# A change to a kernel

A Trainium2 kernel in raw Bass. Each change is traced through the code before it is run; then its result is given, and at the end why.

## The inputs

From the reference program:

~~~python
kernel_name = 'mk_seq_preln_d2_jaxref_r4_3c6320'
~~~

The reference program's inputs, by name, type and shape:

~~~text
L0_attn_x: float32 [16, 512, 256]
L0_attn_Wq: float32 [256, 256]
L0_attn_bq: float32 [256]
L0_attn_Wk: float32 [256, 256]
L0_attn_Wv: float32 [256, 256]
L0_attn_bv: float32 [256]
L0_attn_Wo: float32 [256, 256]
L0_attn_bo: float32 [256]
L0_ffn_w1_w: float32 [1024, 256]
L0_ffn_w1_s: float32 [1024]
L0_ffn_w2_w: float32 [1024, 256]
L0_ffn_w2_s: float32 [1024]
L0_ffn_h1_w: float32 [1024, 1024]
L0_ffn_h1_s: float32 [1024]
L0_ffn_h2_w: float32 [1024, 1024]
L0_ffn_h2_s: float32 [1024]
L0_ffn_w3_w: float32 [256, 1024]
L0_ffn_w3_s: float32 [256]
L1_attn_w_q: float32 [256, 256]
L1_attn_b_q: float32 [256]
L1_attn_w_k: float32 [256, 256]
L1_attn_b_k: float32 [256]
L1_attn_w_v: float32 [256, 256]
L1_attn_b_v: float32 [256]
L1_attn_w_out: float32 [256, 256]
L1_attn_b_out: float32 [256]
L1_ffn_weight: float32 [256, 256]
L1_ffn_aux_weight1: float32 [256, 256]
L1_ffn_aux_weight2: float32 [256, 256]
L1_ffn_bias: float32 [256]
~~~

## The kernel

This version passes the check below. Parts that the changes do not touch are left out, as marked.

~~~python
from collections import namedtuple
from contextlib import ExitStack
import numpy as np
import concourse.bass as bass
from concourse import mybir
F32 = mybir.dt.float32
F32R = mybir.dt.float32r
U16 = mybir.dt.uint16
I32 = mybir.dt.int32
ALU = mybir.AluOpType
ACT = mybir.ActivationFunctionType
AX = mybir.AxisListType
P = 128
D = 256
KD = D // P
HID = 1024
KH = HID // P
S = 512
NB = S // P
T = 16
HEAD = 16
HT = S // 2
HB = HT // P
PAIRS = KH // 2
SLOTS = 4
WHOLES = 2
# ... lines 27 to 43 stand in the diff
    "CST": STATS,
    "CNO": {"xn_ready": NB},
    "CQ": {"key_bias": 2},
    "CB": {"bias_added": 1},
    "DST": STATS,
# ... lines 49 to 59 left out
    "CP": {"att_fill": 1, "prob_hi_ready": 1},
    "CO": {"att_fill": 1, "inverse": 1},
    "CF": {"att_fill": 2, "tanh_done": 2, "out_ready": 1},
    "LT": {"att_fill": 2, "xt_hi_ready": 2},
# ... lines 64 to 70 stand in the diff
    "WIDE": {},
    "FA": {"att_fill": 1},
    "TA0": {},
    "TA1": {"fold_hi": 1},
    "TA2": {"fold_hi": 1},
# ... lines 76 to 80 left out
RING_OF = {"": "att_fill", "a": "att_fill", "p": "att_fill", "m": "att_fill", "n": "att_fill", "c": "att_fill", "d": "ffn_fill", "f": "ffn_fill"}
NOT_SEMAPHORES = {"ffn_fill", "att_fill", "a_tile"}
LATE = "ln_stats ln_pow xn_ready key_bias bias_added xt_hi_ready v_hi_ready z_hi_ready row_max exp_bias prob_hi_ready inverse tanh_done out_ready".split()
def own_name(name, who):
# ... lines 85 to 91 stand in the diff
    for word in plan.split():
        who, _, name = word.rpartition(":")
        kind = name.rstrip("0123456789")
        digits = name[len(kind):]
        steps.append((kind, int(digits) if digits else 0, who))
# ... lines 97 to 103 stand in the diff
    return [s for s in PLAN if s[2] in whose]
CHECKED = ["w12", "h1", "h2", "w3"]
def total(steps):
    out = {}
# ... lines 108 to 113 left out
class Counts:
    def __init__(self, start, rate=None, it=None):
        self.now, self.rate, self.it = dict(start), rate or {}, it
        self.seen = {}
    def value(self, name, k=0):
        v = self.now.get(name, 0) + k
        r = self.rate.get(name, 0)
        return v if self.it is None or not r else self.it * r + v
    def bank(self, ring, k):
        v = self.now.get(ring, 0) + k
        n, r = v // RING + 1, self.rate.get(ring, 0) // RING
        return v % RING, (n if self.it is None or not r else self.it * r + n)
    def ago(self, ring, kind, j, late=False):
        return self.seen[kind, j, late].get(ring, 0) - self.now.get(ring, 0)
# ... lines 128 to 133 left out
        other.seen = dict(self.seen)
        return other
STAGE_OF = {"AST": "A", "BST": "B", "CST": "C", "DST": "C", "ES": "E"}
def stage_of(step):
    return "E" if step[2] == "d" else STAGE_OF[step[0]]
def before(value):
# ... lines 140 to 146 stand in the diff
BODY = PLAN
END = steps_from("""
# ... lines 149 to 155 stand in the diff
    "FIRST": None,
    "BODY": None,
    "END": None,
}
# ... lines 160 to 174 left out
def build(nc, a):
    with ExitStack() as ctx:
# ... lines 177 to 186 left out
        w3 = sb("w3", [P, KH, D], F32R)
# ... lines 188 to 196 left out
        wf = hi_lo("wf", [P, KD, D])
# ... lines 198 to 202 left out
        bv_row, bo_row, s3_row, bout_row, fb_row, u_row = (rows[:, r, :] for r in range(6))
        ident = sb("ident", [P, P])
        ones = sb("ones", [P, P])
        head_mask = sb("head_mask", [P, P])
        x = sb("x", [P, SLOTS, NB, D])
        xn_b = sb("xn_b", [P, HB, D])
        half_hi = sb("half_hi", [P, KD, HT], F32R)
        half_lo = sb("half_lo", [P, KD, HT], F32R)
        act0_hi = sb("act0_hi", [P, KH, HT], F32R)
        squares_at = -(-nc.sbuf_base // 32) * 32
        act_hi = [act0_hi, sb("act1_hi", [P, KH, HT], F32R)]
# ... lines 214 to 216 left out
        whole = sb("whole", [P, WHOLES, 2, HT])
        w_tmp = xn_b
        xn = sb("xn", [P, NB, D])
        silu_q = xn[:].rearrange("p (k b) d -> p k (b d)", k=KD)
        xt = hi_lo("xt", [P, KD, S])
        qz_hi = sb("qz_hi", [P, KD, S], F32R)
# ... lines 223 to 228 stand in the diff
        staged_at = -(-nc.sbuf_base // 32) * 32
        staged = sb("staged", [P, 4, KD, D])
        values = [nc.alloc_sbuf_tensor_at("values_hi", [P, NB, D], F32R, offset=staged_at), m_parts[:].rearrange("p h k d -> p (h k) d")]
        prob_t = [nc.alloc_sbuf_tensor_at(f"prob_t_{part}", [P, NB, P], F32R, offset=staged_at + 4 * P * NB * n)
# ... lines 233 to 250 left out
        def late(name, shape, at, dt=F32R):
# ... lines 252 to 259 left out
        late_end = late("end", [P, NB, D], 9 * NB * D, F32)
        late_end_t = [late(f"end_t_{part}", [P, KD, S], (10 + n) * NB * D) for n, part in enumerate(("hi", "lo"))]
# ... lines 262 to 270 left out
        w_bounced = [[sem(f"{n}_bounced{half}") for half in range(2)] for n in CHECKED]
        w_loaded = [[sem(f"{n}_loaded{half}") for half in range(2)] for n in CHECKED]
# ... lines 273 to 286 left out
        def steps_of(part, steps, counts, slots, order):
            at = {}
# ... lines 289 to 291 left out
            for step, piece in order or [(step, "") for step in steps]:
                here = at[step][0] if piece == "a" else at[step].pop(0)
# ... lines 294 to 318 left out
        def wait(eng, which, value):
            if value is not None and not (isinstance(value, int) and value <= 0):
                eng.wait_ge(which, value)
# ... lines 322 to 328 left out
        def to_fill(eng, c, ring, k):
            b, n = c.bank(ring, k)
            wait(eng, taken[ring][b], before(n))
            return banks[ring][b], full[ring][b]
        def filled(eng, c, ring, k):
            b, n = c.bank(ring, k)
            eng.wait_ge(full[ring][b], n)
            return banks[ring][b], taken[ring][b]
        def wait_taken(eng, c, ring, k):
            b, n = c.bank(ring, k)
# ... lines 339 to 344 stand in the diff
            halves = checked[j // 10].bitcast(U16).rearrange("p (n h) -> p n h", h=2)[:, :, 0]
            piece = halves[:, j % 10 * LOOK:(j % 10 + 1) * LOOK]
            return piece[:, :SQUARED], piece[:, SQUARED:]
        row2 = lambda row: row[:, None, :].broadcast_to([P, 2, D])
# ... lines 349 to 354 left out
        def _(sp):
            sp.dma_start(x[:, 0], x_in[0]).then_inc(x_loaded[0], 16)
            sp.dma_start(raw_wkv[:, :, 0:D], km("wk0T")).then_inc(a_loaded, 16)
            sp.dma_start(raw_wkv[:, :, D:2 * D], km("wv0T")).then_inc(a_loaded, 16)
            sp.dma_start(raw_wq, km("wq0T")).then_inc(q_loaded, 16)
            sp.dma_start(rows[:, 0:5, :], a["rows"][None].broadcast_to([P, 5, D])).then_inc(small_loaded, 16)
# ... lines 361 to 367 left out
            def part_of(name, half):
                rows_of = a[name].shape[0]
                return slice(0, rows_of) if half is None else slice(half * rows_of // 2, (half + 1) * rows_of // 2)
            def bounce(layer, name, half=None):
                piece = part_of(name, half)
                sp.dma_start(a["scratch_" + name][piece], a[name][piece]).then_inc(w_bounced[layer][half or 0], 16)
            def land(layer, name, tile, half=None, sem_of=None):
                source = a["scratch_" + name][part_of(name, half)].rearrange("(k p) n -> p k n", p=P)
                sp.dma_start(tile.bitcast(F32), source).then_inc(w_loaded[layer][half or sem_of or 0], 16)
# ... lines 377 to 392 stand in the diff
            bounce(3, "w3T")
            sp.wait_ge(w_bounced[2][1], 16)
            land(2, "h2T", h2[:, KH // 2:], 1)
# ... lines 396 to 405 left out
            for t in range(T - SLOTS):
                sp.wait_ge(s["out_ready"], t + 1)
# ... lines 408 to 410 left out
            for t in range(T - SLOTS, T):
                if t == T - 1:
                    for b in range(NB):
                        sp.wait_ge(s["late_out_ready"], b + 1)
                        sp.dma_start(x_out[t][:, b], x[:, t % SLOTS, b]).then_inc(x_stored, 16)
                else:
                    sp.wait_ge(s["out_ready"], t + 1)
                    sp.dma_start(x_out[t], x[:, t % SLOTS]).then_inc(x_stored, 16)
            sp.wait_ge(x_stored, 16 * (T - 1 + NB))
        @block.gpsimd
        def _(pool):
            pool.memset(ident[:], 0.0).then_inc(consts, 1)
            pool.memset(head_mask[:], 1.0).then_inc(consts, 1)
            pool.memset(ones[:], 1.0).then_inc(consts, 1)
# ... lines 425 to 434 left out
            def add_bias(c, own, xs, bias_row):
                pool.wait_ge(small_loaded, 16 * 3)
                wait_apart(pool, s[own.own + "xn_ready"], c.value(own.own + "xn_ready"))
# ... lines 438 to 444 left out
            def part(step, c, slots):
                kind, j, who = step
                own = own_of[who]
                if kind == "ES":
# ... lines 449 to 458 stand in the diff
                    add_bias(c, own, x[:, slots[who]], bo_row if kind == "AB" else bout_row)
                elif kind == "U":
                    n = c.now.get("ffn_ready", 0)
                    pool.wait_ge(s["hi_ready"], c.value("hi_ready", 1))
                    blocks = slice(2 * j, 2 * j + 2)
                    pool.tensor_tensor(act_lo[0][:, blocks], whole[:, n % WHOLES], act_hi[0][:, blocks].bitcast(F32),
                                       ALU.subtract).then_inc(s["ffn_ready"], 1)
                elif kind == "CF":
                    for g in range(2):
                        wait_apart(pool, s[own.own + "tanh_done"], c.value(own.own + "tanh_done", g + 1))
                        xs = x[:, slots[who], 2 * g:2 * g + 2, :]
                        last = pool.tensor_tensor(xs, xs, own.kv_b[:, 2 * g:2 * g + 2, :], ALU.add)
                    last.then_inc(s[own.own + "out_ready"], 1)
            walk(part, POOL_ORDERS)
        @block.vector
        def _(dve):
# ... lines 475 to 488 left out
            def normalise(c, own, xs, out, stage, nb):
                dve.wait_ge(s[own.own + "ln_pow"], c.value(own.own + "ln_pow"))
                for b in range(nb):
                    dve.tensor_scalar(out[:, b, :], xs[:, b, :], mv_of[stage][:, b, 0:1],
                                      rstd_of[stage][:, b:b + 1], ALU.subtract, ALU.mult).then_inc(s[own.own + "xn_ready"], 1)
            def part(step, c, slots, share=""):
                kind, j, who = step
                own = own_of[who]
                if kind == "AST":
                    n = c.value("a_tile")
                    dve.wait_ge(x_loaded[n % SLOTS], 16 * (n // SLOTS + 1))
                    statistics(c, own, x[:, slots[who]], "A", NB, share)
                elif kind == "CST":
# ... lines 502 to 507 stand in the diff
                    dve.wait_ge(s[own.own + "xn_ready"], c.value(own.own + "xn_ready"))
                    for b in range(NB):
                        last = dve.tensor_tensor_reduce(own.kv_b[:, b, :], own.xn[:, b, :], u_row, 1.0, 0.0,
                                                        ALU.mult, ALU.add, own.cq[:, 0, b:b + 1])
# ... lines 512 to 519 left out
                elif kind == "ES":
                    b, n = c.bank(own.ring, c.ago(own.ring, "CO", j, True))
                    dve.wait_ge(taken[own.ring][b], n)
                    dve.bn_stats(st[:, j, :], x[:, slots[who], j, :]).then_inc(s["late_ln_stats"], 1)
# ... lines 524 to 528 left out
                elif kind == "EN":
                    dve.wait_ge(s["late_ln_pow"], c.value("late_ln_pow"))
                    dve.tensor_scalar(own.xn[:, j, :], x[:, slots[who], j, :], mv_of["E"][:, j, 0:1],
                                      rstd_of["E"][:, j:j + 1], ALU.subtract, ALU.mult).then_inc(s["late_xn_ready"], 1)
                elif kind == "ET":
                    bank, out = filled(dve, c, own.ring, 0)
                    dve.wait_ge(s["late_xt_hi_ready"], c.value("late_xt_hi_ready", 1))
# ... lines 536 to 543 stand in the diff
                        b, n = c.bank("att_fill", c.ago("att_fill", "AO", 0) + 1)
                        wait_apart(dve, taken["att_fill"][b], n)
                    statistics(c, own, xs[:, HB * j:HB * j + HB], "B", HB)
# ... lines 547 to 557 stand in the diff
                                c.value(own.own + "xn_ready", c.ago(own.own + "xn_ready", norm, 0, who == "d") + NB))
                    wait(dve, s["xt_lo_ready"], c.value("xt_lo_ready"))
                    for there in range(P // 2 if share == "b" else 0, P // 2 if share == "a" else P, SQ):
                        for here in range(0, P, SQ):
                            into = turned[there:there + SQ].rearrange("p k (b n) -> p b k n", b=NB)
# ... lines 563 to 567 left out
                elif kind == "TL":
                    for k in range(KD):
                        dve.wait_ge(s["xt_hi_ready"], c.value("xt_hi_ready", c.ago("xt_hi_ready", "T", 0) + k + 1))
                        dve.tensor_tensor(own.xt[1][:, k, :], turned[:, k, :], own.xt[0][:, k, :].bitcast(F32),
                                          ALU.subtract).then_inc(s["xt_lo_ready"], 1)
                elif kind == "BT":
# ... lines 574 to 579 stand in the diff
                    bank, out = filled(dve, c, "ffn_fill", 1)
                    wait(dve, s["ffn_ready"], c.value("ffn_ready", 1 - WHOLES))
                    for o in range(2):
                        last = dve.scalar_tensor_tensor(whole[:, n % WHOLES, o, :], two(bank)[:, o, :],
                                                        scales[:, 1, 2 * j + o:2 * j + o + 1],
                                                        gated[:, j % 2, o, :], ALU.mult, ALU.mult)
                    last.then_inc(out, 1)
                    wait_taken(dve, c, "ffn_fill", 1)
# ... lines 588 to 601 stand in the diff
                elif kind == "AKV":
                    if j == 0 and c.it is None:
                        dve.wait_ge(small_loaded, 16 * 3)
                    if j == 0:
                        wait(dve, s[own.own + "out_ready"], c.value(own.own + "out_ready"))
                    dve.wait_ge(s["k_silu"], c.value("k_silu", 1))
                    bank, out = filled(dve, c, "att_fill", 0)
                    dve.tensor_tensor(kv_b[:, j, :], bank[:, D:2 * D], bv_row, ALU.add).then_inc(out, 1)
                    dve.tensor_scalar(xn[:, j, :], xn[:, j, :], 1.0, None, ALU.add).then_inc(s["phik_ready"], 1)
                elif kind == "AQ":
                    for k in range(KD):
# ... lines 613 to 616 left out
                        dve.scalar_tensor_tensor(qz[1][:, k, :], silu_q[:, k, :], 1.0, qz[0][:, k, :].bitcast(F32),
                                                 ALU.add, ALU.subtract).then_inc(s["phiq_ready"], 1)
                elif kind == "SCALE":
                    dve.tensor_scalar(scaled_bq[:], cols[:, 0, :], HEAD ** -0.25, None, ALU.mult).then_inc(wide, 1)
                elif kind == "AS":
# ... lines 622 to 624 left out
                    dve.tensor_tensor(kv[:], four(bank)[:, 0:2, :], head_mask[:, None, :].broadcast_to([P, 2, P]),
                                      ALU.mult).then_inc(out, 1)
                elif kind == "AM":
                    bank, out = filled(dve, c, "att_fill", 0)
                    dve.wait_ge(s["m_hi_ready"], c.value("m_hi_ready", 1))
                    dve.tensor_tensor(m_sb[1], two(bank), m_sb[0].bitcast(F32), ALU.subtract).then_inc(out, 1)
                elif kind == "CZ":
                    for k in range(KD):
                        bank, out = filled(dve, c, own.ring, k)
                        dve.wait_ge(s[own.own + "z_hi_ready"], c.value(own.own + "z_hi_ready", k + 1))
                        dve.scalar_tensor_tensor(own.qz[1][:, k, :], bank[:], z_bias[:, k:k + 1],
                                                 own.qz[0][:, k, :].bitcast(F32), ALU.add, ALU.subtract).then_inc(out, 1)
                elif kind == "AO":
                    dve.wait_ge(s[own.own + "bias_added"], c.value(own.own + "bias_added"))
                    for g in range(2):
                        bank, out = filled(dve, c, "att_fill", g)
                        xs = x[:, slots[who], 2 * g:2 * g + 2, :]
                        dve.tensor_tensor(xs, two(bank), xs, ALU.add).then_inc(out, 1)
                elif kind == "CV":
                    for g in range(2):
                        bank, out = filled(dve, c, own.ring, g)
                        dve.wait_ge(s[own.own + "v_hi_ready"], c.value(own.own + "v_hi_ready", g + 1))
                        blocks = slice(2 * g, 2 * g + 2)
                        dve.tensor_tensor(own.values[1][:, blocks, :], two(bank), own.values[0][:, blocks, :].bitcast(F32),
                                          ALU.subtract).then_inc(out, 1)
# ... lines 650 to 654 left out
                elif kind == "CS":
                    bank, _ = filled(dve, c, own.ring, 0)
# ... lines 657 to 659 left out
                    dve.scalar_tensor_tensor(own.sm[:, 1, q], own.sm[:, 0, q], own.cq[:, 1, q], own.cq[:, 1, q],
                                             ALU.add, ALU.subtract).then_inc(s[own.own + "row_max"], 1)
# ... lines 662 to 664 left out
                elif kind == "CO":
# ... lines 666 to 671 left out
                    dve.scalar_tensor_tensor(xs, bank[:, 0:D], own.sm[:, 4, q], xs, ALU.mult, ALU.add).then_inc(out, 1)
                elif kind == "CF":
                    for g in range(2):
                        bank, out = filled(dve, c, own.ring, g)
                        dve.tensor_tensor(own.kv_b[:, 2 * g:2 * g + 2, :], two(bank), row2(fb_row), ALU.add).then_inc(out, 1)
# ... lines 677 to 687 left out
                elif kind in ("TA", "TAKE"):
                    def take_split(ring, k, dst, nth):
                        bank, out = filled(dve, c, ring, k)
                        dve.tensor_copy(dst[0][:], two(bank)).then_inc(s["fold_hi"], 1)
                        dve.wait_ge(s["fold_hi"], nth)
                        dve.tensor_tensor(dst[1][:], two(bank), dst[0][:].bitcast(F32), ALU.subtract).then_inc(out, 1)
                    if kind == "TA":
                        made = c.ago("ffn_fill", "FA", j)
                        if j == 0:
                            bank, out = filled(dve, c, "ffn_fill", made)
                            dve.tensor_copy(t1, two(bank)).then_inc(out, 1)
                        else:
                            take_split("ffn_fill", made, wz if j == 1 else wvo, j)
                    else:
# ... lines 702 to 706 left out
                        dve.tensor_tensor(bout_row, two(bank)[:, 0, :], bout_row, ALU.add).then_inc(out, 1)
# ... lines 708 to 712 left out
                elif kind == "CHECK":
                    bank, out = filled(dve, c, "att_fill", 0)
                    dve.tensor_reduce(flag[:, j:j + 1], bank[:, 0:2 * LOOKS[j]], AX.X, ALU.add).then_inc(out, 1)
                    if j == len(CHECKED) - 1:
                        wait_taken(dve, c, "att_fill", 0)
                        dve.tensor_reduce(flag[:, 4:5], flag[:, 0:4], AX.X, ALU.add).then_inc(all_checked, 1)
            walk(part, DVE_ORDERS)
        @block.scalar
        def _(act):
            def part(step, c, slots):
# ... lines 723 to 731 stand in the diff
                        act.activation(own.xt[0][:, k, :], turned[:, k, :], ACT.Copy)\
                           .then_inc(s[own.own + "xt_hi_ready"], 1)
# ... lines 734 to 739 stand in the diff
                    bank, out = filled(act, c, "ffn_fill", 0)
                    for o in range(2):
                        last = act.activation(gated[:, j % 2, o, :], two(bank)[:, o, :], ACT.Silu,
                                              scale=scales[:, 0, 2 * j + o:2 * j + o + 1])
                    last.then_inc(out, 1)
                elif kind in ("G", "H"):
                    n = c.now.get("ffn_ready", 0)
                    act.wait_ge(s["ffn_ready"], c.value("ffn_ready", 1 - WHOLES))
                    bank, out = filled(act, c, "ffn_fill", 0)
                    layer = 2 if kind == "G" else 3
                    for o in range(2):
# ... lines 751 to 756 stand in the diff
                       .then_inc(s["k_silu"], 1)
                elif kind == "AQ":
                    act.wait_ge(wide, 1)
                    for k in range(KD):
# ... lines 761 to 763 left out
                elif kind == "CV":
                    for g in range(2):
                        bank, _ = filled(act, c, own.ring, g)
                        act.activation(own.values[0][:, 2 * g:2 * g + 2, :], two(bank), ACT.Copy)\
                           .then_inc(s[own.own + "v_hi_ready"], 1)
                elif kind == "AM":
                    bank, _ = filled(act, c, "att_fill", 0)
                    act.activation(m_sb[0], two(bank), ACT.Copy).then_inc(s["m_hi_ready"], 1)
                elif kind == "CZ":
                    for k in range(KD):
                        bank, _ = filled(act, c, own.ring, k)
# ... lines 775 to 782 left out
                elif kind == "CP":
                    bank, _ = filled(act, c, own.ring, 0)
                    act.activation(own.prob_t[0][:], four(bank), ACT.Copy).then_inc(s[own.own + "prob_hi_ready"], 1)
                elif kind == "CF":
                    for g in range(2):
                        wait_taken(act, c, own.ring, g)
                        act.activation(own.kv_b[:, 2 * g:2 * g + 2, :], own.kv_b[:, 2 * g:2 * g + 2, :], ACT.Tanh)\
                           .then_inc(s[own.own + "tanh_done"], 1)
                elif kind == "ET":
                    bank, _ = filled(act, c, own.ring, 0)
# ... lines 793 to 800 stand in the diff
                    act.activation(early_squares[:] if j < 20 else late_squares[:, :SQUARED], low_halves(j)[0], ACT.Square,
                                   accum_out=lowsum[:, j // 10, 2 * (j % 10) + 1:2 * (j % 10) + 2])\
                       .then_inc(s["look_sum"], 1)
                elif kind == "PREP":
                    act.wait_ge(q_loaded if j else a_loaded, 16 * 2)
                    act.activation((wq if j else wkv)[0][:], raw_wq if j else raw_wkv, ACT.Copy).then_inc(s["split_hi"], 1)
            walk(part, ACT_ORDERS)
        @block.tensor
        def _(pe):
# ... lines 810 to 815 left out
            def pairs3(lhsT, rhs):
                return [(lhsT[0], rhs[0]), (lhsT[0], rhs[1]), (lhsT[1], rhs[0])]
            def product3(out, blocks):
                return product(out, [pair for lhsT, rhs in blocks for pair in pairs3(lhsT, rhs)])
            def of(parts, *index):
                return [part[(slice(None), *index)] for part in parts]
            def ffn_products(c, layer, emit):
# ... lines 823 to 825 left out
                if layer not in flags:
                    wait_taken(pe, c, "att_fill", c.ago("att_fill", "CHECK", layer))
                    flags[layer] = pe.value_load(flag[0:1, layer:layer + 1].bitcast(I32))
                with pe.If(flags[layer] == 0):
# ... lines 830 to 849 stand in the diff
                def emit(view):
                    for k in halves(piece, KH):
                        if j == 0 and k % 2 == 0:
                            pe.wait_ge(s["ffn_ready"], c.value("ffn_ready", k // 2 + 1 - PAIRS))
# ... lines 854 to 861 left out
                ffn_products(c, layer, emit)
            def part(step, c, slots, piece=""):
                kind, j, who = step
# ... lines 865 to 877 stand in the diff
                        pe.wait_ge(s[own.own + "xn_ready"], c.value(own.own + "xn_ready", c.ago(own.own + "xn_ready", "BNO", j) + b + 1))
                        for k in range(KD):
                            last = pe.transpose(two(bank)[:, k, b * P:(b + 1) * P],
                                                xn_b[:, b, k * P:(k + 1) * P], ident[:])
# ... lines 882 to 888 stand in the diff
                            for o in range(2):
                                cols_o = slice((2 * j + o) * P, (2 * j + o + 1) * P)
                                last = product(two(bank)[:, o, :],
                                               [(view(w12[:, which, k, cols_o]), view(moving[:, k, :]))
                                                for k in range(KD) for moving in (half_hi, half_lo)])
                            last.then_inc(done, 1)
                    ffn_products(c, 0, emit)
                elif kind == "G":
                    hidden(c, 1, h1, 0, j, piece)
# ... lines 898 to 919 stand in the diff
                    tok = slice(j * P, (j + 1) * P)
# ... lines 921 to 926 stand in the diff
                        bank, done = to_fill(pe, c, "att_fill", o)
                        out_o = slice(o * P, (o + 1) * P)
                        product3(bank[:], [(of(wq, k, out_o), of(xt, k, slice(None))) for k in range(KD)])\
# ... lines 930 to 938 left out
                elif kind == "AM":
                    wait_taken(pe, c, "att_fill", c.ago("att_fill", "AS", 0))
# ... lines 941 to 944 left out
                elif kind == "AO":
                    wait_taken(pe, c, "att_fill", c.ago("att_fill", "AM", 0))
                    pe.wait_ge(s["phiq_ready"], c.value("phiq_ready"))
                    for g in halves(piece, 2):
                        bank, done = to_fill(pe, c, "att_fill", g)
                        for b in range(2):
                            tok = slice((2 * g + b) * P, (2 * g + b + 1) * P)
                            last = product3(two(bank)[:, b, :],
# ... lines 953 to 960 stand in the diff
                            last = product3(two(bank)[:, b, :],
# ... lines 962 to 967 stand in the diff
                        product3(bank[:], [(of(wz, k, out_o), of(own.xt, k, slice(None))) for k in range(KD)])\
                            .then_inc(done, 1)
                elif kind == "CS":
                    if j == 0:
                        for k in range(KD):
                            wait_taken(pe, c, own.ring, c.ago(own.ring, "CZ", 0, who == "d") + k)
                    bank, done = to_fill(pe, c, own.ring, 0)
                    tok = slice(j * P, (j + 1) * P)
                    product3(bank[:], [(of(own.qz, k, tok), of(own.xt, k, slice(None))) for k in range(KD)])\
                        .then_inc(done, 1)
                elif kind == "CP":
                    wait_taken(pe, c, own.ring, c.ago(own.ring, "CS", j, who == "d"))
# ... lines 980 to 983 left out
                elif kind == "CO":
                    if j == 0:
                        for g in range(2):
                            wait_taken(pe, c, own.ring, c.ago(own.ring, "CV", 0, who == "d") + g)
                    wait_taken(pe, c, own.ring, c.ago(own.ring, "CP", j, who == "d"))
                    bank, done = to_fill(pe, c, own.ring, 0)
                    everything = slice(None)
# ... lines 991 to 998 stand in the diff
                            last = product3(two(bank)[:, b, :],
                                            [(of(own.xt, k, tok), of(wf, k, slice(None))) for k in range(KD)])
                        last.then_inc(done, 1)
                elif kind == "ET":
                    bank, done = to_fill(pe, c, own.ring, 0)
                    pe.wait_ge(s["late_xn_ready"], c.value("late_xn_ready", c.ago("late_xn_ready", "EN", j, True) + 1))
                    for k in range(KD):
# ... lines 1006 to 1016 stand in the diff
                    bank, done = to_fill(pe, c, "ffn_fill", 0)
                    for o in range(KD):
                        last = product(two(bank)[:, o, :],
                                       [(left[:, k, o * P:(o + 1) * P], right[:, k, :]) for k in range(KD)])
                    last.then_inc(done, 1)
                elif kind == "FOLD":
# ... lines 1023 to 1033 left out
                    wait_taken(pe, c, "ffn_fill", c.ago("ffn_fill", "FA", 0))
# ... lines 1035 to 1041 left out
                elif kind == "CHECK":
# ... lines 1043 to 1045 left out
                    product(bank[:, 0:2 * LOOKS[j]], [(ones[:], lowsum[:, j, 0:2 * LOOKS[j]])]).then_inc(done, 1)
# ... lines 1047 to 1086 left out
~~~

## The check

Each version is built for the chip and then run in the instruction-level simulator with its race detector on. The run must end, and the outputs must be finite and agree with the reference within bounds. A version can fail by a data race, a semaphore race, a deadlock, NaN or inf, wrong values, a read of memory that it has not written, or a refusal by the build. The simulator fills memory that was never written with NaN and refuses most reads of bytes that still belong to an earlier tile.

## Change 1, to the kernel above

~~~diff
--- before.py
+++ after.py
@@ -27,17 +27,20 @@
 RING = 4
 EPS = 1e-5
 LOOK = 2048
-SQUARED = 768
+SQUARED = 1024
 SQ = 32
 STATS = {"ln_stats": 3, "ln_pow": 1}
 ADDS = {
     "U": {"ffn_fill": 2, "hi_ready": 1, "ffn_ready": 1},
     "G": {"ffn_fill": 1, "hi_ready": 1, "ffn_ready": 1},
     "H": {"ffn_fill": 1, "hi_ready": 1, "ffn_ready": 1},
-    "W": {"ffn_fill": 1, "b_done": 1},
+    "W0": {"ffn_fill": 2, "b_done": 1},
+    "W1": {"ffn_fill": 1, "b_done": 1},
     "BST": STATS,
     "BNO": {"xn_ready": HB},
     "BT": {"ffn_fill": 1, "bt_hi": 1},
+    "NT": {"b_turned": 1, "bt_hi": 1},
+    "NTL": {"bt_lo": 1},
     "AST": {**STATS, "a_tile": 1},
     "ANO": {"xn_ready": NB},
     "AB": {"bias_added": 1},
@@ -64,7 +67,7 @@
     "ES": {**STATS},
     "EN": {"xn_ready": 1},
     "ET": {"att_fill": 1, "xt_hi_ready": 1},
-    "EF": {"att_fill": 1, "tanh_done": 1, "out_ready": 1},
+    "EF": {"att_fill": 1, "out_ready": 1},
     "WARM": {},
     "SCALE": {},
     "PREP": {"split_hi": 1, "split_lo": 1},
@@ -85,7 +88,7 @@
     return "late_" + name if who == "d" and name in LATE else name
 def added(step):
     kind, number, who = step
-    adds = ADDS[f"{kind}{number}" if kind == "TA" else kind]
+    adds = ADDS[f"{kind}{number}" if kind in ("TA", "W") else kind]
     return {RING_OF[who] if name == "att_fill" else own_name(name, who): n for name, n in adds.items()}
 def steps_from(plan):
     steps = []
@@ -97,7 +100,7 @@
     return steps
 PLAN = steps_from("""
     U0 c:CST U1 U2 U3 c:CNO G0 c:LT c:CB c:CQ G1 c:CV c:CZ G2 c:CS0 G3 c:CP0 c:CS1 c:CS2 c:CO0 c:CP1 c:CS3
-    H0 c:CO1 c:CP2 H1 c:CO2 BST1 c:CP3 BNO1 a:AST H2 c:CO3 c:DST H3 BT1 c:DNO W0 c:LT a:ANO U0 U1 c:CF a:T a:TL
+    H0 c:CO1 c:CP2 H1 c:CO2 BST1 c:CP3 BNO1 a:AST H2 c:CO3 c:DST H3 NT1 NTL1 c:DNO W0 c:LT a:ANO U0 U1 c:CF a:T a:TL
     U2 U3 a:AB a:AKV0 a:AKV1 a:AKV2 G0 a:AKV3 G1 G2 a:AS a:AQ a:AM G3 a:AO H0 H1 n:BST0 n:BNO0 H2 H3 n:BT0
     W1""")
 def only(*whose):
@@ -140,7 +143,7 @@
     return None if isinstance(value, int) and value <= 1 else value - 1
 FIRST = steps_from("""
     WARM24 p:AST p:ANO p:AB PREP0 p:LT p:AKV0 SCALE p:AKV1 p:AKV2 p:AKV3 PREP1 p:AS f:FA0 p:AQ a:AST f:FA1 p:AM f:FA2
-    f:TA0 p:AO a:ANO a:LT LOOK00 LOOK01 f:TA1 m:BST0 a:AKV0 a:AKV1 f:TA2 m:BNO0 WARM4 m:BT0 CHECK0
+    f:TA0 p:AO a:ANO a:LT LOOK00 LOOK01 f:TA1 m:BST0 a:AKV0 a:AKV1 f:TA2 m:BNO0 m:BT0 CHECK0
     U0 U1 U2 U3 LOOK10 a:AB LOOK11 a:AKV2 LOOK12 a:AKV3 LOOK13 CHECK1 a:AS a:AQ
     G0 a:AM G1 a:AO WIDE G2 LOOK20 LOOK21 FOLD0 TAKE0 G3 LOOK22 LOOK23 CHECK2 LOOK30
     H0 CHECK3 H1 BST1 BNO1 H2 H3 BT1 W0 U0 U1 U2 U3 G0 G1 G2 G3 H0 H1 n:BST0 n:BNO0 H2 H3 n:BT0 W1""")
@@ -149,7 +152,7 @@
     U0 U1 U2 U3 G0 G1 G2 G3 H0 H1 BST1 BNO1 H2 H3 BT1 W0 U0 U1 U2 U3 G0 G1 G2 G3 H0 H1 c:CST c:CNO H2 c:LT H3 c:CB W1
     d:CST c:CQ c:CV c:CZ d:CNO d:LT c:CS0 c:CS1 d:CB d:CQ d:CV c:CP0 c:CO0 d:CZ c:CP1 c:CO1 c:CS2 c:CS3
     d:CS0 d:CS1 c:CP2 c:CO2 c:CP3 c:CO3 d:CP0 d:CO0 c:DST d:CS2 d:CP1 d:ES0 d:CO1 d:EN0 c:DNO d:CS3 d:ET0 c:LT d:ES1 d:EN1
-    d:CP2 d:EF0 c:CF d:CO2 d:ET1 d:EF1 d:ES2 d:CP3 d:EN2 d:CO3 d:ET2 d:EF2 d:ES3 d:EN3 d:ET3 d:EF3""")
+    d:CP2 d:EF0 c:CF d:CO2 d:ET1 d:EF1 d:ES2 d:CP3 d:EN2 d:CO3 d:ES3 d:ET2 d:EF2 d:EN3 d:ET3 d:EF3""")
 def order_from(plan):
     return [(steps_from(word.rstrip("ab"))[0], word[len(word.rstrip("ab")):]) for word in plan.split()]
 PE_ORDERS = {
@@ -223,6 +226,7 @@
         turned_at = -(-nc.sbuf_base // 32) * 32
         qz = [qz_hi, sb("qz_lo", [P, KD, S], F32R)]
         turned = nc.alloc_sbuf_tensor_at("turned", [P, KD, S], F32, offset=turned_at)
+        turned_b = nc.alloc_sbuf_tensor_at("turned_b", [P, KD, HT], F32, offset=turned_at)
         kv_b = sb("kv_b", [P, NB, D])
         m_parts = sb("m_parts", [P, 2, KD, D], F32R)
         m_sb = [m_parts[:, 0], m_parts[:, 1]]
@@ -339,6 +343,8 @@
             eng.wait_ge(taken[ring][b], n)
         two = lambda bank: bank[:].rearrange("p (a n) -> p a n", a=2)
         four = lambda bank: bank[:].rearrange("p (a n) -> p a n", a=4)
+        by_block = lambda bank: bank[:].rearrange("p (b k n) -> p b k n", b=2, k=KD)
+        tokens_of = lambda xt, g: xt.rearrange("p k (g b n) -> p g b k n", g=2, b=2)[:, g]
         def landed(j):
             return w_loaded[j // 10][j % 10 * 2 // LOOKS[j // 10]]
         def low_halves(j):
@@ -377,16 +383,16 @@
             bounce(0, "w1T")
             bounce(0, "w2T")
             sp.dma_start(x[:, 1], x_in[1]).then_inc(x_loaded[1], 16)
+            bounce(1, "h1T", 0)
             sp.wait_ge(w_bounced[0][0], 16 * 2)
             land(0, "w1T", w12[:, 0])
             land(0, "w2T", w12[:, 1], None, 1)
-            bounce(1, "h1T", 0)
             bounce(1, "h1T", 1)
             sp.wait_ge(w_bounced[1][0], 16)
             land(1, "h1T", h1[:, :KH // 2], 0)
-            bounce(2, "h2T", 0)
             sp.wait_ge(w_bounced[1][1], 16)
             land(1, "h1T", h1[:, KH // 2:], 1)
+            bounce(2, "h2T", 0)
             bounce(2, "h2T", 1)
             sp.wait_ge(w_bounced[2][0], 16)
             land(2, "h2T", h2[:, :KH // 2], 0)
@@ -449,10 +455,6 @@
                     pool.wait_ge(s["late_ln_stats"], c.value("late_ln_stats", 3))
                     pool.tensor_tensor(rstd_of["E"][:, j:j + 1], var_eps_of["E"][:, j:j + 1], minus_half[:, 0:1], ALU.pow)\
                         .then_inc(s["late_ln_pow"], 1)
-                elif kind == "EF":
-                    pool.wait_ge(s["late_tanh_done"], c.value("late_tanh_done", 1))
-                    xb = x[:, slots[who], j, :]
-                    pool.tensor_tensor(xb, xb, late_end[:, j, :], ALU.add).then_inc(s["late_out_ready"], 1)
                 elif kind in STAGE_OF:
                     inverse_deviation(c, own, stage_of(step), HB if kind == "BST" else NB)
                 elif kind in ("AB", "CB"):
@@ -502,6 +504,8 @@
                     wait_apart(dve, s["b_done"], c.value("b_done"))
                     statistics(c, own, x[:, slots[who]], stage_of(step), NB, share)
                 elif kind in ("ANO", "CNO", "DNO"):
+                    if kind == "ANO":
+                        wait(dve, s["phiq_ready"], c.value("phiq_ready"))
                     wait(dve, s["turned"], c.value("turned"))
                     normalise(c, own, x[:, slots[who]], own.xn, "A" if kind == "ANO" else "E" if who == "d" else "C", NB)
                 elif kind == "CQ":
@@ -536,8 +540,9 @@
                     dve.tensor_tensor(late_end_t[1][:, :, j * P:(j + 1) * P], four(bank)[:, 0:KD, :],
                                       late_end_t[0][:, :, j * P:(j + 1) * P].bitcast(F32), ALU.subtract).then_inc(out, 1)
                 elif kind == "EF":
-                    bank, out = filled(dve, c, own.ring, 0)
-                    dve.tensor_tensor(late_end[:, j, :], bank[:, 0:D], fb_row, ALU.add).then_inc(out, 1)
+                    wait_taken(dve, c, own.ring, 0)
+                    xb = x[:, slots[who], j, :]
+                    dve.tensor_tensor(xb, xb, late_end[:, j, :], ALU.add).then_inc(s["late_out_ready"], 1)
                 elif kind == "BST":
                     xs = x[:, slots[who]]
                     if j == 0:
@@ -547,11 +552,11 @@
                 elif kind == "BNO":
                     normalise(c, own, x[:, slots[who], HB * j:HB * j + HB], xn_b, "B", HB)
                 elif kind == "LT":
-                    for k in range(KD):
-                        bank, out = filled(dve, c, own.ring, k)
-                        dve.wait_ge(s[own.own + "xt_hi_ready"], c.value(own.own + "xt_hi_ready", k + 1))
-                        dve.tensor_tensor(own.xt[1][:, k, :], bank[:], own.xt[0][:, k, :].bitcast(F32), ALU.subtract)\
-                           .then_inc(out, 1)
+                    for g in range(2):
+                        bank, out = filled(dve, c, own.ring, g)
+                        dve.wait_ge(s[own.own + "xt_hi_ready"], c.value(own.own + "xt_hi_ready", g + 1))
+                        dve.tensor_tensor(tokens_of(own.xt[1], g), by_block(bank), tokens_of(own.xt[0], g).bitcast(F32),
+                                          ALU.subtract).then_inc(out, 1)
                 elif kind == "T":
                     norm = "ANO" if who in "ap" else "DNO" if ("DNO", 0, who == "d") in c.seen else "CNO"
                     dve.wait_ge(s[own.own + "xn_ready"],
@@ -574,6 +579,20 @@
                     bank, out = filled(dve, c, "ffn_fill", 0)
                     dve.wait_ge(s["bt_hi"], c.value("bt_hi", 1))
                     dve.tensor_tensor(half_lo[:], two(bank), half_hi[:].bitcast(F32), ALU.subtract).then_inc(out, 1)
+                elif kind == "NT":
+                    dve.wait_ge(s["xn_ready"], c.value("xn_ready", c.ago("xn_ready", "BNO", j) + HB))
+                    wait(dve, s["bt_lo"], c.value("bt_lo"))
+                    for there in range(P // 2 if share == "b" else 0, P // 2 if share == "a" else P, SQ):
+                        for here in range(0, P, SQ):
+                            into = turned_b[there:there + SQ].rearrange("p k (b n) -> p b k n", b=HB)
+                            last = dve.transpose(into[:, :, :, here:here + SQ],
+                                                 xn_b[here:here + SQ].rearrange("p b (k n) -> p b k n", k=KD)
+                                                 [:, :, :, there:there + SQ])
+                    if share != "a":
+                        last.then_inc(s["b_turned"], 1)
+                elif kind == "NTL":
+                    dve.wait_ge(s["bt_hi"], c.value("bt_hi"))
+                    dve.tensor_tensor(half_lo[:], turned_b[:], half_hi[:].bitcast(F32), ALU.subtract).then_inc(s["bt_lo"], 1)
                 elif kind == "U":
                     n = c.now.get("ffn_ready", 0)
                     wait_taken(dve, c, "ffn_fill", 0)
@@ -588,14 +607,18 @@
                     dve.tensor_copy(act_hi[0][:, 2 * j:2 * j + 2], whole[:, n % WHOLES]).then_inc(s["hi_ready"], 1)
                 elif kind in ("G", "H"):
                     n, dst, blocks = c.now.get("ffn_ready", 0), 1 if kind == "G" else 0, slice(2 * j, 2 * j + 2)
-                    wait_taken(dve, c, "ffn_fill", 0)
-                    dve.tensor_copy(act_hi[dst][:, blocks], whole[:, n % WHOLES]).then_inc(s["hi_ready"], 1)
                     dve.wait_ge(s["hi_ready"], c.value("hi_ready", 1))
                     dve.tensor_tensor(act_lo[dst][:, blocks], whole[:, n % WHOLES], act_hi[dst][:, blocks].bitcast(F32),
                                       ALU.subtract).then_inc(s["ffn_ready"], 1)
                 elif kind == "W":
-                    bank, out = filled(dve, c, "ffn_fill", 0)
-                    dve.tensor_tensor(w_tmp[:], two(bank), row2(s3_row), ALU.mult).then_inc(out, 1)
+                    if j == 0:
+                        for b in range(HB):
+                            bank, out = filled(dve, c, "ffn_fill", b)
+                            dve.tensor_tensor(w_tmp[:, b, :], bank[:, 0:D], s3_row, ALU.mult).then_inc(out, 1)
+                        wait_taken(dve, c, "ffn_fill", 1)
+                    else:
+                        bank, out = filled(dve, c, "ffn_fill", 0)
+                        dve.tensor_tensor(w_tmp[:], two(bank), row2(s3_row), ALU.mult).then_inc(out, 1)
                     wait_taken(dve, c, "ffn_fill", 0)
                     xs = x[:, slots[who], HB * j:HB * j + HB, :]
                     dve.tensor_tensor(xs, xs, w_tmp[:], ALU.add).then_inc(s["b_done"], 1)
@@ -723,9 +746,9 @@
                 kind, j, who = step
                 own = own_of[who]
                 if kind == "LT":
-                    for k in range(KD):
-                        bank, _ = filled(act, c, own.ring, k)
-                        act.activation(own.xt[0][:, k, :], bank[:], ACT.Copy).then_inc(s[own.own + "xt_hi_ready"], 1)
+                    for g in range(2):
+                        bank, _ = filled(act, c, own.ring, g)
+                        act.activation(tokens_of(own.xt[0], g), by_block(bank), ACT.Copy).then_inc(s[own.own + "xt_hi_ready"], 1)
                 elif kind == "T":
                     act.wait_ge(s["turned"], c.value("turned", 1))
                     for k in range(KD):
@@ -734,6 +757,10 @@
                 elif kind == "BT":
                     bank, _ = filled(act, c, "ffn_fill", 0)
                     act.activation(half_hi[:], two(bank), ACT.Copy).then_inc(s["bt_hi"], 1)
+                elif kind == "NT":
+                    act.wait_ge(s["b_turned"], c.value("b_turned", 1))
+                    filled(act, c, "ffn_fill", c.ago("ffn_fill", "U", 3) + 1)
+                    act.activation(half_hi[:], turned_b[:], ACT.Copy).then_inc(s["bt_hi"], 1)
                 elif kind == "U":
                     if j >= 2:
                         wait_taken(act, c, "ffn_fill", -3)
@@ -751,6 +778,9 @@
                         last = act.activation(whole[:, n % WHOLES, o, :], two(bank)[:, o, :], ACT.Gelu,
                                               scale=scales[:, layer, 2 * j + o:2 * j + o + 1])
                     last.then_inc(out, 1)
+                    wait_taken(act, c, "ffn_fill", 0)
+                    act.activation(act_hi[1 if kind == "G" else 0][:, 2 * j:2 * j + 2], whole[:, n % WHOLES], ACT.Copy)\
+                       .then_inc(s["hi_ready"], 1)
                 elif kind == "AKV":
                     bank, _ = filled(act, c, "att_fill", 0)
                     act.activation(xn[:, j, :], bank[:, 0:D], ACT.Silu, scale=HEAD ** -0.25)\
@@ -793,8 +823,8 @@
                     act.activation(late_end_t[0][:, :, j * P:(j + 1) * P], four(bank)[:, 0:KD, :], ACT.Copy)\
                        .then_inc(s["late_xt_hi_ready"], 1)
                 elif kind == "EF":
-                    wait_taken(act, c, own.ring, 0)
-                    act.activation(late_end[:, j, :], late_end[:, j, :], ACT.Tanh).then_inc(s["late_tanh_done"], 1)
+                    bank, out = filled(act, c, own.ring, 0)
+                    act.activation(late_end[:, j, :], bank[:, 0:D], ACT.Tanh).then_inc(out, 1)
                 elif kind == "LOOK":
                     act.wait_ge(landed(j), 16)
                     wait(act, s["look_sum"], c.value("look_sum"))
@@ -830,20 +860,27 @@
                     emit(lambda ap: ap)
                 with pe.Else():
                     emit(lambda ap: ap.bitcast(F32))
-            def wait_turned(c, own, who):
+            def wait_turned(c, own, who, sides=range(2)):
                 turns = [c.seen[kind, 0, False].get("xt_hi_ready", 0) if (kind, 0, False) in c.seen else -1
                          for kind in ("T", "LT")]
                 if turns[0] > turns[1] and who != "d":
                     pe.wait_ge(s["xt_lo_ready"], c.value("xt_lo_ready"))
                     return
-                for k in range(KD):
-                    wait_taken(pe, c, own.ring, c.ago(own.ring, "LT", 0, who == "d") + k)
+                for g in sides:
+                    wait_taken(pe, c, own.ring, c.ago(own.ring, "LT", 0, who == "d") + g)
+            def wait_half(c):
+                turns = {(at.get("bt_hi", 0), kind, j) for (kind, j, _), at in c.seen.items() if kind in ("BT", "NT")}
+                _, kind, j = max(turns, default=(0, "NT", 0))
+                if kind == "BT":
+                    wait_taken(pe, c, "ffn_fill", c.ago("ffn_fill", "BT", j))
+                else:
+                    pe.wait_ge(s["bt_lo"], c.value("bt_lo"))
             def halves(piece, n):
                 return range(n // 2 if piece == "b" else 0, n // 2 if piece == "a" else n)
-            def begun(c, ring, piece):
+            def begun(c, ring, piece, k=0):
                 if piece != "b":
-                    return to_fill(pe, c, ring, 0)
-                b, _ = c.bank(ring, 0)
+                    return to_fill(pe, c, ring, k)
+                b, _ = c.bank(ring, k)
                 return banks[ring][b], full[ring][b]
             def hidden(c, layer, weights, src, j, piece):
                 bank, done = begun(c, "ffn_fill", piece)
@@ -865,13 +902,14 @@
                 own = own_of[who]
                 if kind == "LT":
                     norm = "ANO" if who in "ap" else "DNO" if ("DNO", 0, who == "d") in c.seen else "CNO"
-                    pair = [to_fill(pe, c, own.ring, k) for k in range(KD)]
+                    pair = [to_fill(pe, c, own.ring, g) for g in range(2)]
                     for b in range(NB):
                         pe.wait_ge(s[own.own + "xn_ready"], c.value(own.own + "xn_ready", c.ago(own.own + "xn_ready", norm, 0, who == "d") + b + 1))
-                        for k, (bank, done) in enumerate(pair):
-                            last = pe.transpose(four(bank)[:, b, :], own.xn[:, b, k * P:(k + 1) * P], ident[:])
-                            if b == NB - 1:
-                                last.then_inc(done, 1)
+                        bank, done = pair[b // 2]
+                        for k in range(KD):
+                            last = pe.transpose(by_block(bank)[:, b % 2, k, :], own.xn[:, b, k * P:(k + 1) * P], ident[:])
+                        if b % 2:
+                            last.then_inc(done, 1)
                 elif kind == "BT":
                     bank, done = to_fill(pe, c, "ffn_fill", 0)
                     for b in range(HB):
@@ -882,7 +920,7 @@
                     last.then_inc(done, 1)
                 elif kind == "U":
                     if j == 0 and piece != "b":
-                        wait_taken(pe, c, "ffn_fill", -1 if c.it is None and c.now["ffn_fill"] == 4 else -2)
+                        wait_half(c)
                     def emit(view):
                         for which in halves(piece, 2):
                             bank, done = to_fill(pe, c, "ffn_fill", which)
@@ -898,22 +936,25 @@
                 elif kind == "H":
                     hidden(c, 2, h2, 1, j, piece)
                 elif kind == "W":
-                    bank, done = begun(c, "ffn_fill", piece)
+                    banks_of = [begun(c, "ffn_fill", piece, b) for b in range(HB if j == 0 else 1)]
                     def emit(view):
                         for k in halves(piece, KH):
                             if k % 2 == 0:
                                 pe.wait_ge(s["ffn_ready"], c.value("ffn_ready", k // 2 + 1 - PAIRS))
                             for b in range(HB):
+                                bank, done = banks_of[b if j == 0 else 0]
+                                into = bank[:, 0:D] if j == 0 else two(bank)[:, b, :]
                                 for half, part_of in enumerate((act_hi[0], act_lo[0])):
-                                    last = pe.matmul(two(bank)[:, b, :], view(part_of[:, k, b * P:(b + 1) * P]),
-                                                     view(w3[:, k, :]), start=k == 0 and b == 0 and half == 0,
+                                    last = pe.matmul(into, view(part_of[:, k, b * P:(b + 1) * P]),
+                                                     view(w3[:, k, :]), start=k == 0 and (b == 0 or j == 0) and half == 0,
                                                      stop=k == KH - 1 and half == 1, skip_group_check=True)
-                        if piece != "a":
-                            last.then_inc(done, 1)
+                                if k == KH - 1 and (b == HB - 1 or j == 0):
+                                    last.then_inc(done, 1)
                     ffn_products(c, 3, emit)
                 elif kind == "AKV":
+                    if j % 2 == 0:
+                        wait_turned(c, own, who, [j // 2])
                     if j == 0:
-                        wait_turned(c, own, who)
                         if c.it is None:
                             pe.wait_ge(s["split_lo"], 1)
                     bank, done = to_fill(pe, c, "att_fill", 0)
@@ -921,6 +962,7 @@
                     product3(bank[:], [(of(xt, k, tok), of(wkv, k, slice(None))) for k in range(KD)])\
                         .then_inc(done, 1)
                 elif kind == "AQ":
+                    wait_turned(c, own, who)
                     if c.it is None and piece != "b":
                         pe.wait_ge(s["split_lo"], 2)
                     for o in halves(piece, KD):
@@ -953,8 +995,8 @@
                                             [(of(qz, k, tok), of(m_sb, k, slice(None))) for k in range(KD)])
                         last.then_inc(done, 1)
                 elif kind == "CV":
-                    wait_turned(c, own, who)
                     for g in halves(piece, 2):
+                        wait_turned(c, own, who, [g])
                         bank, done = to_fill(pe, c, own.ring, g)
                         for b in range(2):
                             tok = slice((2 * g + b) * P, (2 * g + b + 1) * P)
@@ -962,6 +1004,7 @@
                                             [(of(own.xt, k, tok), of(wvo, k, slice(None))) for k in range(KD)])
                         last.then_inc(done, 1)
                 elif kind == "CZ":
+                    wait_turned(c, own, who)
                     for o in halves(piece, KD):
                         bank, done = to_fill(pe, c, own.ring, o)
                         out_o = slice(o * P, (o + 1) * P)
@@ -991,8 +1034,8 @@
                     product3(bank[:, 0:D], [(of(own.prob_t, b, everything), of(own.values, b, everything)) for b in range(NB)])\
                         .then_inc(done, 1)
                 elif kind == "CF":
-                    wait_turned(c, own, who)
                     for g in halves(piece, 2):
+                        wait_turned(c, own, who, [g])
                         bank, done = to_fill(pe, c, own.ring, g)
                         for b in range(2):
                             tok = slice((2 * g + b) * P, (2 * g + b + 1) * P)
@@ -1006,11 +1049,14 @@
                         last = pe.transpose(four(bank)[:, k, :], own.xn[:, j, k * P:(k + 1) * P], ident[:])
                     last.then_inc(done, 1)
                 elif kind == "EF":
+                    bank, done = to_fill(pe, c, own.ring, 0)
+                    pe.matmul(bank[:, 0:D], ones[0:1, :], fb_row[0:1], start=True, stop=False)
                     wait_taken(pe, c, own.ring, c.ago(own.ring, "ET", j, True))
-                    bank, done = to_fill(pe, c, own.ring, 0)
                     tok = slice(j * P, (j + 1) * P)
-                    product3(bank[:, 0:D], [(of(late_end_t, k, tok), of(wf, k, slice(None))) for k in range(KD)])\
-                        .then_inc(done, 1)
+                    pairs = [pair for k in range(KD) for pair in pairs3(of(late_end_t, k, tok), of(wf, k, slice(None)))]
+                    for n, (lhsT, rhs) in enumerate(pairs):
+                        last = pe.matmul(bank[:, 0:D], lhsT, rhs, start=False, stop=n == len(pairs) - 1)
+                    last.then_inc(done, 1)
                 elif kind == "FA":
                     pe.wait_ge(c_loaded, 16 * 7)
                     left, right = ((raw_a1, raw_f), (raw_q, raw_k), (raw_v, raw_out))[j]
~~~

### Trace

1. Hunks in order.
- SQUARED goes 768→1024. ADDS splits W into W0 (two fills) and W1 (one), adds NT/NTL with b_turned, bt_hi and bt_lo, and drops EF's tanh_done.
- `added` keys W by number. BODY uses NT1 NTL1 for BT1, FIRST loses WARM4, and END moves d:ES3 before d:ET2.
- `turned_b` [P,2,256] is laid at `turned_at`. Views `by_block` and `tokens_of` are new.
- SP's bounce DMAs are reordered.
- EF leaves Pool: PE adds the bias row, ACT applies Tanh from PSUM, DVE adds to x.
- ANO gains a phiq_ready wait. LT is split by token halves. NT/NTL are added on DVE and ACT.
- G/H's high copy moves from DVE to ACT. W0 uses two banks.
- PE: `wait_turned` takes sides, `wait_half` is new, and `begun` takes k.

2. Fill totals. BODY has 8 U steps at 2 = 16, 16 G/H steps = 16, W0 = 2, W1 = 1, n:BT0 = 1: 36, a multiple of RING 4. Before it was 16+16+2+2 = 36. `r // RING` = 9 is exact, so bank numbers stay fixed across trips.

3. W0 on PE. `banks_of` takes fills 0 and 1. For j=0 each bank gets `start` at k=0, half 0, and its increment at k=7 (`k == KH - 1 and (b == HB - 1 or j == 0)`). Piece "a" stops at k=3 and increments nothing. For j=1 one bank is started once at b=0 and incremented at b=1. The Trainium skill's PSUM page says the first flag clears the whole bank's bits; at j=1 block b=1 writes disjoint columns whose bits are clear, so it overwrites. DVE then waits `filled` for b=0,1, and `wait_taken` 1 and 0 before reading `w_tmp`. Closed.

4. Does `turned_b` overwrite live data? It shares an address with `turned`, and `qz_lo` is allocated next from the same base, so all three may overlap. At NT1 the last readers of qz_lo are c:CS0..CS3 on PE. DVE's CS step waits `filled(dve, c, own.ring, 0)` for CS3, earlier in the plan. The previous trip's ACT read of `turned` was awaited by TL through xt_hi_ready. Safe.

5. NT data flow. DVE waits xn_ready at BNO1's start + 2, and both blocks are normalised. Shapes: input [32,2,2,32] from `xn_b`, output [32,2,2,32] in `turned_b`. `there` and `here` cover 4×4 squares, so every byte is written. b_turned +1; ACT waits it and copies to `half_hi`; bt_hi +1; NTL waits it and subtracts; bt_lo +1.

6. Can ACT overwrite `half_hi` while PE still reads it? Readers are the first U0..U3. ACT does `filled(..., ago("ffn_fill","U",3) + 1)`, the second fill of U3, which is PE's last product with it. `half_lo` is written behind bt_hi, so behind that too.

7. Does the later a:T overwrite `turned_b` too soon? ACT's read ended before bt_hi, which DVE awaited. NTL's read ended before bt_lo, which PE awaits at U0; DVE's U0 waits PE's fill, and a:T follows U0 U1. W0's overwrite of `xn_b` follows bt_hi, which follows the transposes.

8. `wait_half`. FIRST: at m:BT0 ffn_fill is 3 (FA0-2), and at U0 it is 4, so ago = -1, the old constant. At BODY's first U0 the greatest bt_hi snapshot is n:BT0, followed by W1: ago = -2, as before. At BODY's second U0 NT1 is latest, so bt_lo is awaited at it+1. END's second U0 finds its own BT1, followed by W0's two fills: ago -3, which names BT1's fill properly. How `seen` passes from part to part is in omitted lines; older `ago` calls use the same route.

9. G/H copy on ACT. Gelu increments `taken`; ACT waits it with `wait_taken(act, c, "ffn_fill", 0)` before reading `whole`, so the same-engine read is ordered. Is `act_hi[1]` still being read by the former half's H on PE? ACT's `filled` for G_j means PE has passed those. H writing `act_hi[0]` follows all G products likewise. Reuse of `whole`: ffn_ready at 1-WHOLES needs the subtract two back, itself behind hi_ready.

10. hi_ready now has two incrementing engines. Can ACT's G0 increment overtake DVE's U3? PE's G0 waits ffn_ready for all four pairs, and Pool's U3 increment follows hi_ready of U3. ACT G0 needs PE's fill. In the other direction DVE's U0 follows its own H3 wait on hi_ready. ffn_ready is ordered by the same chain. No race.

11. Early squares beside `act1_hi`: ACT writes there in LOOK, and ACT now writes G0's copy. PE's G0 first loads flag[1], behind DVE's CHECK1 release, so ACT's looks are past. Space: 1024 is half of LOOK; the scratch declarations are omitted.

12. LT. Bank g holds [b2,k2,128] = 512 floats, exactly a bank. `tokens_of` gives [P,2,2,128], so shapes match. g=0 is incremented after b=1 and g=1 after b=3. AKV0 waits g=0, AKV2 g=1; CV and CF wait per g; AQ and CZ wait both, and CS follows.

13. EF. PE opens the bank with a K=1 product `ones[0:1]` × `fb_row[0:1]`, giving fb on all 128 rows, then adds six products without start; all stay on PE. fb_row is loaded before DVE work that PE has long awaited. ACT Tanh reads PSUM, legal, writes `late_end[:, j]` and increments `taken`; DVE waits it, adds, and increments late_out_ready, which SP reads as b+1. DVE order is EF0..EF3, matching. x's CO write is behind ES's wait on taken. `late_tanh_done` has no printed waiter left.

14. END move. d:ES3 needs d:CO3, which stands before it; EN3 waits ln_pow after ES3. No cycle: ES3 needs only CO3's release.

15. SP. Each `land` still follows its wait: w_bounced[0][0] ≥ 32, [1][0] ≥ 16, [1][1] ≥ 16, [2][0] ≥ 16. bounce(2,·) precedes its waits. The ANO wait names DVE increments already issued. WARM4's removal takes only warming products as printed.

16. Weighing. No fault is met. The riskiest new access is DVE writing `turned_b` over qz_lo, closed by `filled` in CS3; next is ACT's write of `half_hi`, closed by the U3+1 fill. Omitted lines (engine orders, scratch sizes) leave some doubt. The forecast is a pass.

Verdict before the run: it passes the check (chance of passing: 80 in 100).

### Result

The version failed with a data race.

~~~text
RaceCondition: Single-core race (core 0)
READ(half_hi) without proper synchronization with prior op WRITE(half_hi) which is Activation instruction #98, but this READ is only synchronized with Activation instructions through #97.
Prior Instruction I-6578 : ACT Activation wait:S[ffn_fill_full3]>=10 out=[dt.float32r@half_hi_set:[[512, 128], [1, 512]]] in=[dt.float32@ffn_fill_3_set:[[512, 128], [1, 512]], 0, 1, 0] func=ActivationFunctionType.Copy  update:S[bt_hi]++1
Current Instruction I-11344 :  PE Matmult wait:S[ffn_fill_taken1]>=10 out=[dt.float32@ffn_fill_1_set:[[512, 128], [1, 256]]] in=[dt.float32r@half_hi_set:[[512, 128], [1, 256]], dt.float32r@w12_set:[[4096, 128], [1, 128]]] start_tensor_calc=True stop_tensor_calc=False tile_size=(128, 128) tile_position=(0, 0) 
~~~

## Trying a fix

ACT instruction #98 is a `BT` high copy into `half_hi` out of fill bank 3, waiting for count 10: fill 39 from zero. The PE product goes into bank 1, and its own wait, taken1 at 10, belongs to fill 41. FIRST as printed gives `n:BT0` fill 39 and `W1` fill 40, so fill 41 is BODY's first `U0`. There PE knows ACT only through #97, so `wait_half` did not wait for that `BT0`. Likely `seen` starts empty in each part: END's first `c:LT` would otherwise find BODY's `DNO`. Then `default=(0, "NT", 0)` is taken, and PE waits for `bt_lo` at zero, or for the previous `NT1` on later trips. The change put this in place of the constant -2. A repair can name `n:BT0`'s release when nothing is seen. BODY and END both start after `n:BT0 W1`, so one branch in `wait_half` serves both.

~~~diff
--- before.py
+++ after.py
@@ -871,5 +871,8 @@
             def wait_half(c):
                 turns = {(at.get("bt_hi", 0), kind, j) for (kind, j, _), at in c.seen.items() if kind in ("BT", "NT")}
-                _, kind, j = max(turns, default=(0, "NT", 0))
+                if not turns:
+                    wait_taken(pe, c, "ffn_fill", -2)
+                    return
+                _, kind, j = max(turns)
                 if kind == "BT":
                     wait_taken(pe, c, "ffn_fill", c.ago("ffn_fill", "BT", j))
~~~

At BODY's first `U0` the count is 41, so -2 names fill 39: bank 3, count 10. DVE releases it after its low subtract, which follows `bt_hi`, so both halves are covered. Later trips and END keep the same offset, since each starts after `n:BT0 W1`. FIRST and each second `U0` still find their own step. No count or space changes. The risk is a later fault, in NT's aliasing, END's EF or the left-out orders, that this race hid. Chance of passing: 77 in 100.

The patched version passed the check.

The pass bears out that the missing wait was the fault, and with it the reading, left as likely because it rests on left-out lines, that no `BT` or `NT` is recorded at the start of BODY: otherwise the new branch would not run there. The patch cures the race: the restored wait adds no more order than `half_hi` and `half_lo` need, and the whole change stays. The literal -2 holds only while `n:BT0 W1` ends the part before. The patched version was not run on a chip.

## Why change 1 failed

A read of a buffer that another engine wrote has to be ordered, by its own wait or through other waits, after the latest write; `bt_lo` is moved only by `NTL`, and a `BT` never moves it. The rule comes from the Trainium skill's architecture page: the engines run in parallel and synchronize only through semaphores. Before the change the literal `else -2` protected these reads, since it counted back from the present fill and needed no record of steps.

On a chip. The program itself leaves out the wait, so there too PE could read the old `half_hi`; no chip run shows it.

The trace in hindsight. Step 8 went wrong. It claimed that at BODY's first U0 "the greatest bt_hi snapshot is n:BT0", giving -2 "as before", then let the passage of `seen` between parts rest on older `ago` calls. That history was assumed.

The printed code pointed the other way. `Counts.__init__` sets `self.seen = {}`, and the new line itself carries `default=(0, "NT", 0)`. In FIRST, `m:BT0` precedes every U0, so the default matters only at a later part's start. The removed expression used a literal -2 rather than `ago` at this very place.

Step 16 then ranked `turned_b` as the riskiest access and missed this wait. Step 8's values for FIRST's first U0 (-1) and END's second U0 (-3) recount correctly.

To carry over. When a fixed wait is replaced by a lookup in recorded steps, evaluate the empty-record default at the first step of each plan part, and check that the count it waits for is reached only after the last producer's write.
